# A change to a kernel

A Trainium2 kernel in raw Bass. Each change is traced through the code before it is run; then its result is given, and at the end why.

## The kernel

This version passes the check below. Parts that the changes do not touch are left out, as marked.

~~~python
from contextlib import ExitStack
import numpy as np
import concourse.bass as bass
from concourse import mybir
ALU = mybir.AluOpType
ACT = mybir.ActivationFunctionType
AX_X = mybir.AxisListType.X
F32 = mybir.dt.float32
F16 = mybir.dt.float16
BF16 = mybir.dt.bfloat16
EXP_AND_LN = 6
RMAX = bass.bass_isa.ReduceOp.max
P = 128
C = 64
W = 256
WP = W + 2
PATCH = 8
R = 8
KQ = 4 * C
KV = KQ + P
# ... lines 21 to 25 left out
GCOL = 64
ORDER = [0, 2, 1, 3]
TAPS = [(dr, dc) for dr in (-1, 0, 1) for dc in (-1, 0, 1)]
def strips_of_layer1(strips):
    return (strips + 1 + 3) // 4 * 4
def build_program(nc, A, NI, S):
    NS = NI * S
    ROWS = NS * R
# ... lines 34 to 42 stand in the diff
        def sb(name, shape, dt=F32):
            return ctx.enter_context(nc.sbuf_tensor(name, shape, dt))
        def sem(name):
            return ctx.enter_context(nc.semaphore(name))
        bank_pair = [ctx.enter_context(nc.psum_tensor(f"banks{i}", [P, 2, 512], F32)) for i in range(4)]
        bank = [bank_pair[i // 2][:, i % 2, :] for i in range(8)]
        gn_scale = sb("gn_scale", [P, 2, NI])
        gn_bias = sb("gn_bias", [P, 2, NI])
        pair_avg = sb("pair_avg", [P, P])
        bn_alpha = sb("bn_alpha", [P, 1])
        bn_shift = sb("bn_shift", [P, 1])
# ... lines 54 to 57 left out
        inv_wscale = sb("inv_wscale", [P, 1])
        dft = sb("dft", [P, P])
        idft = sb("idft", [P, P])
        imag_sign = sb("imag_sign", [P, 2])
        mean_w = sb("mean_w", [P, P])
        ln_wb = sb("ln_wb", [P, 2])
        proj_w = sb("proj_w", [P, C])
# ... lines 65 to 70 stand in the diff
                return ph.enter_context(nc.sbuf_tensor(name, shape, dt))
            wh = tsb("wh", [P, KV])
            w_dw = tsb("w_dw", [P, 9, KV])
            w_all = tsb("w_all", [P, 9, KV])
# ... lines 75 to 83 left out
            step = ph.enter_context(nc.semaphore("weight_step"))
            maxed = ph.enter_context(nc.semaphore("weight_max"))
            zeroed = ph.enter_context(nc.semaphore("zeros_made"))
            stored = ph.enter_context(nc.semaphore("zeros_stored"))
# ... lines 88 to 90 left out
            blk = ph.enter_context(nc.Block())
            loads = [(wh[:, 0:KQ], "wh"), (w_dw[:, :, 0:KQ], "w_dw"), (bh[:, 0:KQ], "b_hidden_rows"),
                     (bdw[:, 0:KQ], "w_dw_rows"), (bd[:, 0:KQ], "b_dw_rows"),
# ... lines 94 to 100 stand in the diff
                    sp.dma_start(v_rows.rearrange("k p -> p k"), A["v_vecs"]).then_inc(turned, 16)
                for dst, name in loads:
                    sp.dma_start(dst, A[name]).then_inc(loaded, 16)
# ... lines 104 to 106 left out
                for part in range(2):
# ... lines 108 to 111 left out
                sp.wait_ge(zeroed, 1)
                sp.dma_start(y1[:, 0:R, :], zrow[:, 0:R, :]).then_inc(stored, 16)
                n = 16
                for r0 in range(R + ROWS, Y1R, 18):
                    k = min(18, Y1R - r0)
                    sp.dma_start(y1[:, r0:r0 + k, :], zrow[:, 0:k, :]).then_inc(stored, 16)
# ... lines 118 to 120 left out
            def _(pool):
                for t in (bh, bdw, bd):
                    last = nc.gpsimd.memset(t[:, KQ:KV], 0.0)
                last.then_inc(v_cleared, 1)
                nc.gpsimd.memset(zrow[:], 0.0).then_inc(zeroed, 1)
# ... lines 126 to 128 left out
            def _(v):
                count = [0]
                def then(ins):
                    count[0] += 1
                    ins.then_inc(step, 1)
                    v.wait_ge(step, count[0])
                v.wait_ge(loaded, 16 * len(loads))
# ... lines 136 to 141 stand in the diff
                then(v.tensor_tensor(btap[:], btap[:], bd[:], ALU.add))
                then(v.scalar_tensor_tensor(w_dw[:], w_all[:], -1.0, w_all[:], ALU.mult, ALU.max))
                then(v.tensor_reduce(wmax[:, 0:1], w_dw[:].rearrange("p t o -> p (t o)"), AX_X, ALU.max))
                then(v.scalar_tensor_tensor(bh[:], btap[:], -1.0, btap[:], ALU.mult, ALU.max))
# ... lines 146 to 165 left out
        def group_norm_params(blk_sems, v, layer, mv, tmp):
            step, asked, answered, count = blk_sems
            def then(ins):
                count[0] += 1
                ins.then_inc(step, 1)
                v.wait_ge(step, count[0])
# ... lines 172 to 189 left out
        with ExitStack() as ph:
            CH = 2 * R
            NC = ROWS // (2 * CH)
            PER = NC // NI
            NST = CH * W // 512
            xc = ph.enter_context(nc.sbuf_tensor("xc", [P, 2, CH * W], F32))
            st = ph.enter_context(nc.sbuf_tensor("st", [P, NC, NST * 6], F32))
            mv = ph.enter_context(nc.sbuf_tensor("mv", [P, NI, 2], F32))
# ... lines 198 to 200 left out
            step = ph.enter_context(nc.semaphore("gn0_step"))
            asked = ph.enter_context(nc.semaphore("gn0_asked"))
            answered = ph.enter_context(nc.semaphore("gn0_answered"))
# ... lines 204 to 250 left out
            def tsb(name, shape, dt=F32):
                return ph.enter_context(nc.sbuf_tensor(name, shape, dt))
            def tsem(name):
                return ph.enter_context(nc.semaphore(name))
# ... lines 255 to 285 left out
            par_ready = tsem("par_ready")
# ... lines 287 to 336 left out
                def store(row, b):
                    for h in range(2):
                        sp.dma_start(y1[:, bass.ds(row, R), 2 * GCOL * h:2 * GCOL * h + 2 * GCOL],
                                     ys[b][C * h:C * h + C]).then_inc(y_stored[b], 16)
# ... lines 341 to 412 left out
                def conv(b, out, tile):
                    n = 0
                    def one(src, dc, w):
                        nonlocal n
                        px = src[:, 16 * tile + dc + 1:16 * tile + dc + 17, :].rearrange("p c r -> p (c r)")
                        r = pe.matmul(out, px, w, start=n == 0, stop=n == 13)
                        n += 1
                        return r
                    for t, (dr, dc) in enumerate(TAPS):
                        one(hi_lo[b][dr + 1], dc, w_hi[:, t, 0:KQ])
                    for j, dc in enumerate((-1, 0, 1)):
                        one(hi_pair[b], dc, w_lo_pair[:, j, 0:KQ])
                    one(hi_side[b], -1, w_lo_one[:, 0, 0:KQ])
                    return one(hi_ind[b], 0, w_lo_one[:, 1, 0:KQ])
# ... lines 427 to 507 left out
                def high_parts(s):
                    act.wait_ge(xn_masked, s + 1)
                    act.copy(hi_all[:, 1:W + 1, :], xn[:]).then_inc(hi_made, 1)
# ... lines 511 to 571 left out
                def params(s, b):
                    if not isinstance(s, int) or s >= 2:
                        v.wait_ge(xn_masked, s - 1)
                    v.tensor_copy(par[b][:], tab0[:, bass.ds(s, 1), :].rearrange("p a k -> p (a k)")).then_inc(par_ready, 1)
# ... lines 576 to 677 left out
        tab1 = sb("tab1", [P, N1 + 2, 10])
        wr = sb("wr", [P, P])
        with ExitStack() as ph:
            def tsb(name, shape, dt=F32):
                return ph.enter_context(nc.sbuf_tensor(name, shape, dt))
            def tsem(name):
                return ph.enter_context(nc.semaphore(name))
# ... lines 685 to 691 left out
            const = tsb("const", [P, NI])
            vecs = tsb("vecs", [P, 3])
            acc = tsb("acc", [P, 8])
            w_loaded = tsem("w_loaded")
# ... lines 696 to 698 left out
            step = tsem("gn1_step")
# ... lines 700 to 728 left out
            def _(pe):
# ... lines 730 to 734 left out
                def products(img, j, b, first):
                    i = img * (NQ // NI) + j
                    pe.wait_ge(y_loaded[b], i * 32 + 32)
                    for h in range(2):
# ... lines 739 to 741 left out
                        last = pe.matmul(bank[bk][:], wrs[:, img, :], yc[b][:, 2 * h:2 * h + 2, :].rearrange("p r w -> p (r w)"),
                                         start=True, stop=True)
                        last.then_inc(r_made, 1)
                for img in range(NI):
# ... lines 746 to 749 left out
                    if NQ // NI > j0:
                        with pe.Fori(j0, NQ // NI) as j:
                            for b in range(4):
                                products(img, j, b, False)
                pe.wait_ge(asked, 3)
                pe.matmul(bank[1][:, 0:2], half_avg[:], acc[:, 0:2], start=True, stop=True).then_inc(answered, 1)
            @blk.vector
            def _(v):
                PERI = 2 * NS // NI
                for i in range(NI):
# ... lines 760 to 767 stand in the diff
                last.then_inc(scaled, 1)
                with v.Fori(0, NQ) as i:
                    for b in range(4):
                        for h in range(2):
                            v.wait_ge(r_made, i * 8 + (2 * b + h + 1))
                            v.bn_stats(rst[:, bass.ds(i * 4 + b, 1), 6 * h:6 * h + 6].rearrange("p a k -> p (a k)"),
                                       bank[2 + 2 * (b % 2) + h][:]).then_inc(r_read, 1)
                v.wait_ge(r_read, 2 * NS)
                for i in range(NI):
                    last = v.bn_aggr(rmv[:, i, :], rst[:, S * i:S * i + S, :].rearrange("p a k -> p (a k)"))
# ... lines 778 to 796 left out
                for kind, src in ((0, gn_scale), (4, gn_bias)):
# ... lines 798 to 804 left out
                    then(v.memset(tab1[C:P, S:NS + 1:S, kind + 2:kind + 3], 0.0))
                    then(v.memset(tab1[0:C, S:NS + 1:S, kind + 3:kind + 4], 0.0))
        with ExitStack() as ph:
            def tsb(name, shape, dt=F32):
                return ph.enter_context(nc.sbuf_tensor(name, shape, dt))
            def tsem(name):
# ... lines 811 to 837 stand in the diff
            zeroed = tsem("zeroed1")
            par_ready = tsem("par1_ready")
            mid_normed = tsem("mid_normed")
            normed = tsem("normed")
# ... lines 842 to 874 stand in the diff
                if NB1 > 1:
                    with eng.Fori(1, NB1) as i:
                        body(i, False)
            @blk.sync
            def _(sp):
                def load_a(r, r1, b):
                    sp.dma_start(xa[b % 2][0:C], y1_by_parity[:, 1, bass.ds(r, 4), :]).then_inc(xa_loaded[b % 2], 16)
                    sp.dma_start(xa[b % 2][C:P], y1_by_parity[:, 0, bass.ds(r1, 4), :]).then_inc(xa_loaded[b % 2], 16)
                def load_b(r, b):
                    sp.dma_start(xb[b][0:C], y1_by_parity[:, 0, bass.ds(r, 5), :]).then_inc(xb_loaded[b], 16)
# ... lines 885 to 916 stand in the diff
            @blk.gpsimd
            def _(pool):
# ... lines 919 to 1149 stand in the diff
    out = {}
    m = np.arange(P)
    row, patch, col = m % 8, m // 64, m // 8 % 8
# ... lines 1153 to 1160 left out
    for f, (pt, u, w, kind) in enumerate(slots):
# ... lines 1162 to 1171 left out
    tab0 = np.ones((P, NS + 2, 6))
# ... lines 1173 to 1179 left out
    tab1 = np.zeros((P, N1 + 2, 10))
# ... lines 1181 to 1192 left out
    for part in range(2):
        for t, (dr, dc) in enumerate(TAPS):
# ... lines 1195 to 1215 left out
    NS, N1 = NI * S, strips_of_layer1(NI * S)
# ... lines 1217 to 1228 left out
    for part in range(2):
# ... lines 1230 to 1239 left out
    span, span_b, sel = np.zeros((P, P), x.dtype), np.zeros((P, 1), x.dtype), np.zeros((P, 9, P), np.float32)
    for part in (0, 64, 96):
# ... lines 1242 to 1250 left out
    for dc in range(3):
# ... lines 1252 to 1261 left out
    A, feeds = {}, {}
    for name, a in arrays.items():
        feeds[f"in_{name}_dram"] = a
        A[name] = nc.dram_tensor(f"in_{name}_dram", a.shape, mybir.dt.from_np(a.dtype), kind="ExternalInput").ap()
# ... lines 1266 to 1270 left out
~~~

## The check

Each version is built for the chip and then run in the instruction-level simulator with its race detector on. The run must end, and the outputs must be finite and agree with the reference within bounds. A version can fail by a data race, a semaphore race, a deadlock, NaN or inf, wrong values, a read of memory that it has not written, or a refusal by the build. The simulator fills memory that was never written with NaN and refuses most reads of bytes that still belong to an earlier tile.

## Change 1, to the kernel above

~~~diff
--- before.py
+++ after.py
@@ -34,9 +34,10 @@
     NG = NS * 4
     NB = NS // 2
     N1 = strips_of_layer1(NS)
-    Y1R = R * (N1 + 1) + 10
+    Y1R = R * (N1 + 2) + 10
     y1 = nc.dram_tensor("y1_scratch", (C, Y1R, W), F32, kind="Internal").ap()
     v_rows = nc.dram_tensor("v_rows_scratch", (11, P), F32, kind="Internal").ap()
+    k_stack = nc.dram_tensor("k_stack_scratch", (2, 4, 32, 3, 256), BF16, kind="Internal").ap()
     y1_by_parity = y1.rearrange("c (r two) w -> c two r w", two=2)
     out_by_parity = A["out"].rearrange("c (r two) w -> c two r w", two=2)
     with ExitStack() as ctx:
@@ -65,6 +66,7 @@
         proj_scale = sb("proj_scale", [P, C])
         proj_shift = sb("proj_shift", [P, C])
         b_proj = sb("b_proj", [P, 1])
+        y_shift = sb("y_shift", [P, 1])
         tab0 = sb("tab0", [P, NS + 2, 6])
         with ExitStack() as ph:
             def tsb(name, shape, dt=F32):
@@ -94,7 +96,7 @@
                      (b_sel[:], "b_sel"), (ln_wb[:], "ln_wb"), (proj_w[:], "w_projT"),
                      (wh[0:C, KQ:KV], "v_hiddenT"), (wh[C:P, KQ:KV], "v_hiddenT"),
                      (dft[:], "dft"), (idft[:], "idft"), (imag_sign[:], "imag_sign"),
-                     (mean_w[:], "mean_w"), (b_proj[:], "b_proj"), (tab0[:], "tab0"), (pair_avg[:], "pair_avg")]
+                     (mean_w[:], "mean_w"), (b_proj[:], "b_proj"), (y_shift[:], "conv_b"), (tab0[:], "tab0"), (pair_avg[:], "pair_avg")]
             @blk.sync
             def _(sp):
                 with nc.allow_non_contiguous_dma(reason="eleven short rows, once"):
@@ -136,6 +138,7 @@
                 v.wait_ge(v_loaded, 16 * 7)
                 then(v.tensor_scalar(proj_scale[:], proj_w[:], ln_wb[:, 0:1], None, ALU.mult))
                 then(v.tensor_scalar(proj_shift[:], proj_w[:], ln_wb[:, 1:2], None, ALU.mult))
+                then(v.tensor_tensor(b_proj[:], b_proj[:], y_shift[:], ALU.add))
                 for t in range(9):
                     then(v.tensor_tensor(w_all[:, t, :], w_dw[:, t, :], wh[:], ALU.mult))
                 then(v.tensor_tensor(btap[:], bh[:], bdw[:], ALU.mult))
@@ -760,8 +763,12 @@
                     last = v.bn_aggr(mv[:, i, :], y_stats[:, PERI * i:PERI * i + PERI, :].rearrange("p a k -> p (a k)"))
                 last.then_inc(step, 1)
                 v.wait_ge(step, 1)
-                count = [1]
+                v.tensor_scalar(mv[:, :, 0], mv[:, :, 0], y_shift[:, 0:1], None, ALU.subtract).then_inc(step, 1)
+                v.wait_ge(step, 2)
+                count = [2]
                 then = group_norm_params((step, asked, answered, count), v, 1, mv, tmp)
+                then(v.tensor_scalar(const[:], gn_scale[:, 1, :], y_shift[:, 0:1], None, ALU.mult))
+                then(v.tensor_tensor(gn_bias[:, 1, :], gn_bias[:, 1, :], const[:], ALU.subtract))
                 v.wait_ge(w_loaded, 64)
                 for i in range(NI):
                     last = v.tensor_scalar(wrs[:, i, :], wr[:], gn_scale[:, 1, i:i + 1], None, ALU.mult)
@@ -811,27 +818,27 @@
                 return ph.enter_context(nc.semaphore(name))
             xa = [tsb(f"xa{b}", [P, 4, W]) for b in range(2)]
             xb = [tsb(f"xb{b}", [P, 5, W]) for b in range(4)]
-            x_mid = [tsb(f"x_mid{b}", [P, 4, WP]) for b in range(2)]
+            x_mid = [tsb(f"x_mid{b}", [P, 4, WP]) for b in range(4)]
             x_up = [tsb(f"x_up{b}", [P, 4, WP]) for b in range(2)]
             x_down = [tsb(f"x_down{b}", [P, 4, WP]) for b in range(2)]
             par = [tsb(f"par1_{b}", [P, 10]) for b in range(4)]
             rn = tsb("rn", [P, 1024])
             prod = [tsb(f"prod{k}", [P, 1024]) for k in range(9)]
-            inv = tsb("inv", [P, 1024])
+            part_sum = tsb("part_sum", [P, 1024])
             ab = tsb("ab", [P, 1024])
             z = [tsb(f"z{b}", [P, 5, WP]) for b in range(2)]
-            pre = tsb("pre", [P, 1024])
-            ab2 = tsb("ab2", [P, 1024])
+            ab2 = [tsb(f"ab2_{b}", [P, 1024]) for b in range(2)]
             res = [tsb(f"res{b}", [P, 1024]) for b in range(2)]
-            kern = tsb("kern", [P, 1024])
-            kern_rest = tsb("kern_rest", [P, 1024])
-            kern_parts = [tsb(f"kern_parts{b}", [P, 1024], BF16) for b in range(2)]
+            k_parts = tsb("k_parts", [P, 3, 256], BF16)
+            k_rest = tsb("k_rest", [P, 256])
+            kern_parts = [tsb(f"kern_parts{b}", [P, 512], BF16) for b in range(4)]
             sel = tsb("sel", [P, 9, P], BF16)
             sel_f = tsb("sel_f", [P, 9, P])
-            span_w = tsb("span_w", [P, P])
+            span_w = tsb("span_w", [P, 32])
             span_b = tsb("span_b", [P, 1])
             conv_w = tsb("conv_w", [P, 6, P])
             conv_b = tsb("conv_b", [P, 1])
+            neg_b = tsb("neg_b", [P, 1])
             w_loaded = tsem("w1_loaded")
             xa_loaded = [tsem(f"xa_loaded{b}") for b in range(2)]
             xb_loaded = [tsem(f"xb_loaded{b}") for b in range(4)]
@@ -842,33 +849,36 @@
             r_done = tsem("r_done")
             rn_ready = tsem("rn_ready")
             kern_made = tsem("kern_made")
-            kern_copied = tsem("kern_copied")
+            high_made = tsem("high_made")
             rest_made = tsem("rest_made")
             second_made = tsem("second_made")
-            parts_ready = tsem("parts_ready")
+            third_made = tsem("third_made")
+            parts_stored = tsem("parts_stored")
+            parts_stacked = [tsem(f"parts_stacked{b}") for b in range(2)]
             sel_ready = tsem("sel_ready")
             kern_done = tsem("kern_done")
             prod_ready = tsem("prod_ready")
-            half_sum = tsem("half_sum")
             pool_step = tsem("pool_step")
-            sum_step = tsem("sum_step")
+            x_step = tsem("x_step")
             exp_step = tsem("exp_step")
             log_ready = tsem("log_ready")
             z_written = tsem("z_written")
             row_copied = tsem("row_copied")
             z_ready = tsem("z_ready")
             conv_done = [tsem(f"conv_done{h}") for h in range(2)]
-            conv_copied = [tsem(f"conv_copied{h}") for h in range(2)]
             exp2_step = tsem("exp2_step")
             log2_ready = tsem("log2_ready")
-            resid_added = tsem("resid_added")
+            resid_added = [tsem(f"resid_added{h}") for h in range(2)]
             out_ready = tsem("out_ready")
             out_stored = [tsem(f"out_stored{b}") for b in range(2)]
             blk = ph.enter_context(nc.Block())
             b_kern = (bank_pair[0], bank_pair[1])
-            b_r = bank_pair[2]
-            b_c = bank_pair[3]
+            b_x = bank_pair[2]
+            b_c = (bank[6], bank[7])
+            b_r = bank[7]
             flat = lambda t: t[:].rearrange("p a b -> p (a b)")
+            by_half = lambda t: t.rearrange("p (w f) -> p w f", w=2)
+            by_row = lambda t: t.rearrange("p (r w) -> p r w", w=W)
             NB1 = N1 // 4
             def run1(eng, body):
                 body(0, True)
@@ -885,32 +895,61 @@
                     sp.dma_start(xb[b][C:P], y1_by_parity[:, 1, bass.ds(r, 5), :]).then_inc(xb_loaded[b], 16)
                 def store(r, b):
                     for h in range(2):
-                        sp.dma_start(out_by_parity[:, h, bass.ds(r, 4), :],
-                                     res[b % 2][C * h:C * h + C].rearrange("p (r w) -> p r w", w=W)).then_inc(out_stored[b % 2], 16)
+                        sp.dma_start(out_by_parity[:, h, bass.ds(r, 4), :], by_row(res[b][C * h:C * h + C]))\
+                            .then_inc(out_stored[b], 16)
+                def stack_parts(made, b):
+                    sp.wait_ge(third_made, made)
+                    sp.dma_start(k_stack[b % 2].rearrange("q j p f -> (q j) p f"), k_parts[:]).then_inc(parts_stored, 16)
+                def stack_back(h, b):
+                    for p in range(3):
+                        sp.dma_start(by_half(kern_parts[b][C * h + 18 * p:C * h + 18 * p + 18]),
+                                     k_stack[b % 2, 2 * h:2 * h + 2, 0:18, p, :].rearrange("w j f -> j w f")).then_inc(parts_stacked[b % 2], 16)
                 def body(i, first):
                     for k in range(4):
-                        to, of, of1 = (i * 16 + n for n in (4 * (k - 2), 4 * (k + 2), 4 * (k + 2) + 1))
-                        strips_normed, strips_out = i * 4 + (k + 1), i * 4 + (k - 1)
+                        to, of, of_a, of_a1 = (i * 16 + n for n in (4 * (k - 3), 4 * (k + 2), 4 * (k + 3), 4 * (k + 3) + 1))
+                        normed_before, made, given = i * 4 + (k + 2), i * 4 + (k + 3), i * 4 + (k - 1)
+                        given_out, stored = i * 4 + (k - 2), i * 64 + 16 * (k + 3)
                         if not first:
-                            to, of, of1 = sp.snap(to), sp.snap(of), sp.snap(of1)
-                            strips_normed, strips_out = sp.snap(strips_normed), sp.snap(strips_out)
-                        if first and k < 2:
-                            sp.wait_ge(normed, strips_normed)
-                        else:
-                            sp.wait_ge(resid_added, strips_out)
-                        load_a(of, of1, (k + 2) % 4)
+                            to, of, of_a, of_a1 = (sp.snap(n) for n in (to, of, of_a, of_a1))
+                            normed_before, made, given = (sp.snap(n) for n in (normed_before, made, given))
+                            given_out, stored = sp.snap(given_out), sp.snap(stored)
+                        sp.wait_ge(mid_normed, normed_before)
+                        load_a(of_a, of_a1, (k + 1) % 2)
+                        if not (first and k < 3):
+                            sp.wait_ge(out_ready, given_out)
+                            store(to, (k + 1) % 2)
+                        stack_parts(made, k)
+                        sp.wait_ge(parts_stored, stored)
+                        stack_back(0, (k + 2) % 4)
+                        if not (first and k < 2):
+                            sp.wait_ge(resid_added[1], given)
+                        stack_back(1, (k + 2) % 4)
                         load_b(of, (k + 2) % 4)
-                        if not (first and k < 2):
-                            sp.wait_ge(out_ready, strips_out)
-                            store(to, (k - 2) % 4)
-                for dst, name in ((span_w[:], "span_w"), (span_b[:], "span_b"), (sel_f[:], "sel"), (conv_w[:], "conv_w"), (conv_b[:], "conv_b")):
-                    sp.dma_start(dst, A[name]).then_inc(w_loaded, 16)
+                sp.wait_ge(zeroed, 2)
+                for p in range(3):
+                    for h in range(2):
+                        sp.dma_start(sel_f[C * h + 18 * p:C * h + 18 * p + 18], A["sel"][0:18]).then_inc(w_loaded, 16)
+                for dst, name in ((conv_w[:], "conv_w"), (conv_b[:], "conv_b"), (span_w[:], "span_w")):
+                    sp.dma_start(dst, A[name][:, 0:32] if name == "span_w" else A[name]).then_inc(w_loaded, 16)
+                for q in range(4):
+                    sp.dma_start(span_b[32 * q:32 * q + 18], A["span_b"][0:18]).then_inc(w_loaded, 16)
                 for u in range(2):
                     load_a(4 * u, 4 * u + 1, u)
                     load_b(4 * u, u)
+                for u in range(2):
+                    if u == 0:
+                        sp.wait_ge(mid_normed, 1)
+                        load_a(8, 9, 0)
+                    stack_parts(u + 1, u)
+                    sp.wait_ge(parts_stored, 16 * u + 16)
+                    for h in range(2):
+                        stack_back(h, u)
                 run1(sp, body)
                 for b in range(2):
-                    sp.wait_ge(out_stored[b], 32 * ((N1 - 2) // 2))
+                    sp.wait_ge(out_stored[b], 32 * ((N1 - 2 - b) // 2))
+                for b in range(2):
+                    sp.wait_ge(parts_stacked[b], 96 * (N1 // 2 + 1))
+                sp.wait_ge(xa_loaded[0], 32 * (N1 // 2 + 2))
                 sp.wait_ge(xa_loaded[1], 32 * (N1 // 2 + 1))
                 sp.wait_ge(xb_loaded[0], 32 * (N1 // 4 + 1))
                 sp.wait_ge(xb_loaded[1], 32 * (N1 // 4 + 1))
@@ -919,231 +958,274 @@
                 for t in x_mid + x_up + x_down + z:
                     last = nc.gpsimd.memset(t[:], 0.0)
                 last.then_inc(zeroed, 1)
-                for t in kern_parts:
+                for t in kern_parts + [sel_f, span_b]:
                     last = nc.gpsimd.memset(t[:], 0.0)
                 last.then_inc(zeroed, 1)
                 def body(i, first):
                     for k in range(4):
-                        for n in range(5):
+                        for n in range(6):
                             pool.wait_ge(prod_ready, i * 36 + (9 * k + n + 2))
+                            if n == 0 and not (first and k == 0):
+                                pool.wait_ge(x_step, i * 8 + 2 * k)
                             if n:
-                                pool.wait_ge(pool_step, i * 16 + (4 * k + n))
-                            ins = nc.gpsimd.tensor_tensor(prod[0][:], prod[0][:], prod[n + 1][:], ALU.add)
-                            ins.then_inc(pool_step if n < 4 else half_sum, 1)
+                                pool.wait_ge(pool_step, i * 24 + (6 * k + n))
+                            nc.gpsimd.tensor_tensor(part_sum[:], prod[0][:] if n == 0 else part_sum[:], prod[n + 1][:], ALU.add)\
+                                .then_inc(pool_step, 1)
                         if not (first and k < 2):
-                            pool.wait_ge(conv_copied[0], i * 4 + (k - 1))
-                            pool.wait_ge(conv_copied[1], i * 4 + (k - 1))
-                            if not (first and k < 4):
-                                pool.wait_ge(out_stored[k % 2], (i * 4 + (k - 2) - k % 2 - 2) * 16 + 32)
-                            nc.gpsimd.tensor_tensor(res[k % 2][:], pre[:], flat(xb[(k - 2) % 4])[:, 0:1024], ALU.add)\
-                                .then_inc(resid_added, 1)
-                            pool.wait_ge(resid_added, i * 4 + (k - 1))
+                            pool.wait_ge(resid_added[0], i * 4 + (k - 1))
+                            pool.wait_ge(resid_added[1], i * 4 + (k - 1))
                             pool.wait_ge(log2_ready, i * 4 + (k - 1))
-                            nc.gpsimd.tensor_tensor(res[k % 2][:], res[k % 2][:], ab2[:], ALU.add).then_inc(out_ready, 1)
+                            nc.gpsimd.tensor_tensor(res[k % 2][:], res[k % 2][:], ab2[k % 2][:], ALU.add).then_inc(out_ready, 1)
                 run1(pool, body)
             @blk.tensor
             def _(pe):
-                def r_product(u, b, h, before):
-                    if h == 0:
-                        pe.wait_ge(mid_normed, u + 1)
-                        if before:
-                            pe.wait_ge(kern_copied, u + 0)
-                    pe.matmul(b_r[:, h, :], wr[:], x_mid[b][:, 2 * h:2 * h + 2, 1:W + 1], start=True, stop=True)\
-                        .then_inc(r_done, 1)
-                def weights(u, h):
-                    if h == 0:
-                        pe.wait_ge(rn_ready, u + 1)
-                    pe.matmul(b_r[:, h, :], span_w[:], rn[:, 512 * h:512 * h + 512], start=True, stop=True)\
-                        .then_inc(kern_made, 1)
-                def conv(k, h, products):
+                def select(n, b, j):
+                    for h in range(2):
+                        px = slice(C * h, C * h + C)
+                        last = pe.matmul(b_kern[j % 2][:, h, :], sel[px, n, :], kern_parts[b][px, :], start=True, stop=True)
+                    last.then_inc(kern_done, 1)
+                def r_product(b, h):
+                    pe.matmul(b_r[:], wr[:], x_mid[b][:, 2 * h:2 * h + 2, 1:W + 1], start=True, stop=True).then_inc(r_done, 1)
+                def weights():
+                    for q in range(4):
+                        last = pe.matmul(b_r[32 * q:32 * q + 32, 0:256], span_w[:], rn[:, 256 * q:256 * q + 256],
+                                         start=True, stop=True)
+                    last.then_inc(kern_made, 1)
+                def conv(b, h, products):
                     for n in products:
                         j, dc = n // 3, n % 3
-                        last = pe.matmul(b_c[:, h, :], conv_w[:, n, :], z[k % 2][:, 2 * h + j:2 * h + j + 2, dc:dc + W],
+                        last = pe.matmul(b_c[h][:], conv_w[:, n, :], z[b][:, 2 * h + j:2 * h + j + 2, dc:dc + W],
                                          start=n == 0, stop=n == 5)
                     if n == 5:
                         last.then_inc(conv_done[h], 1)
                 def body(i, first):
                     for k in range(4):
-                        pe.wait_ge(parts_ready, i * 4 + (k + 1))
-                        for n in range(9):
-                            if not (first and 9 * k + n < 2):
+                        b = k % 2
+                        any_1, any_2 = not (first and k < 1), not (first and k < 2)
+                        if any_2:
+                            conv(b, 1, (2, 3))
+                        for n in range(1, 9):
+                            if not (first and k == 0 and n < 2):
                                 pe.wait_ge(prod_ready, i * 36 + (9 * k + n - 1))
-                            for h in range(2):
-                                last = pe.matmul(b_kern[(9 * k + n) % 2][:, h, :], sel[:, n, :],
-                                                 kern_parts[k % 2][:, 512 * h:512 * h + 512], start=True, stop=True)
-                            last.then_inc(kern_done, 1)
-                            if n < 5 and not (first and k < 2):
-                                conv(k - 2, 1, (n + 1,))
-                            if n in (4, 5):
-                                r_product(i * 4 + (k + 1), (k + 1) % 2, n - 4, True)
-                            if n >= 7:
-                                weights(i * 4 + (k + 1), n - 7)
-                        if not (first and k == 0):
-                            pe.wait_ge(z_ready, i * 4 + k)
-                            if not (first and k == 1):
-                                pe.wait_ge(conv_copied[0], i * 4 + (k - 1))
-                            conv(k - 1, 0, range(6))
-                            if not (first and k == 1):
-                                pe.wait_ge(conv_copied[1], i * 4 + (k - 1))
-                            conv(k - 1, 1, (0,))
-                pe.wait_ge(w_loaded, 80)
+                            select(n, k, 9 * k + n)
+                            if n == 1 and any_2:
+                                conv(b, 1, (4, 5))
+                            if n == 3:
+                                pe.wait_ge(mid_normed, i * 4 + (k + 3))
+                                if any_2:
+                                    pe.wait_ge(resid_added[1], i * 4 + (k - 1))
+                                else:
+                                    pe.wait_ge(rest_made, i * 4 + (k + 2))
+                                r_product((k + 2) % 4, 0)
+                            if n == 4:
+                                pe.wait_ge(rn_ready, i * 8 + (2 * k + 5))
+                                r_product((k + 2) % 4, 1)
+                            if n == 6:
+                                pe.wait_ge(rn_ready, i * 8 + (2 * k + 6))
+                                weights()
+                            if n == 7 and any_1:
+                                pe.wait_ge(z_ready, i * 4 + k)
+                                if any_2:
+                                    pe.wait_ge(resid_added[0], i * 4 + (k - 1))
+                                conv(1 - b, 0, (0, 1, 2))
+                            if n == 8 and any_1:
+                                conv(1 - b, 0, (3, 4, 5))
+                        pe.wait_ge(prod_ready, i * 36 + (9 * k + 8))
+                        pe.wait_ge(parts_stacked[(k + 1) % 2], i * 192 + (48 * (k + 1 - (k + 1) % 2) + 96))
+                        select(0, (k + 1) % 4, 9 * k + 9)
+                        if any_1:
+                            pe.wait_ge(rest_made, i * 4 + (k + 3))
+                            conv(1 - b, 1, (0, 1))
+                pe.wait_ge(w_loaded, 16 * 13)
                 pe.wait_ge(sel_ready, 1)
-                for h in range(2):
-                    r_product(0, 0, h, False)
-                for h in range(2):
-                    weights(0, h)
+                for u in range(2):
+                    pe.wait_ge(mid_normed, u + 1)
+                    if u:
+                        pe.wait_ge(rest_made, u)
+                    r_product(u, 0)
+                    pe.wait_ge(rn_ready, 2 * u + 1)
+                    r_product(u, 1)
+                    pe.wait_ge(rn_ready, 2 * u + 2)
+                    weights()
+                pe.wait_ge(parts_stacked[0], 96)
+                select(0, 0, 0)
                 run1(pe, body)
             @blk.scalar
             def _(act):
+                def params(u, b):
+                    act.copy(par[b][:], tab1[:, bass.ds(u, 1), :].rearrange("p a k -> p (a k)")).then_inc(par_ready, 1)
                 def norm(u, b, src, s0, dst, col):
                     p = par[b]
-                    act.activation(dst[b % 2][:, 0:3, 1:W + 1], src[:, s0:s0 + 3, :], ACT.Identity,
+                    act.activation(dst[:, 0:3, 1:W + 1], src[:, s0:s0 + 3, :], ACT.Identity,
                                    bias=p[:, 4:5], scale=p[:, 0:1])
-                    return act.activation(dst[b % 2][:, 3, 1:W + 1], src[:, s0 + 3, :], ACT.Identity,
+                    return act.activation(dst[:, 3, 1:W + 1], src[:, s0 + 3, :], ACT.Identity,
                                           bias=p[:, 4 + col:5 + col], scale=p[:, col:col + 1])
                 def norm_mid(u, b, before):
                     act.wait_ge(xa_loaded[b % 2], (u - b % 2) * 16 + 32)
                     act.wait_ge(par_ready, u + 1)
                     if before:
-                        act.wait_ge(prod_ready, (u - 1) * 9)
-                        act.wait_ge(r_done, (u - 1) * 2)
-                    norm(u, b, xa[b % 2], 0, x_mid, 1).then_inc(mid_normed, 1)
+                        act.wait_ge(prod_ready, (u - 3) * 9)
+                    norm(u, b, xa[b % 2], 0, x_mid[b], 1).then_inc(mid_normed, 1)
                 def norm_up(u, b):
                     act.wait_ge(xb_loaded[b], (u - b) * 8 + 32)
-                    norm(u, b, xb[b], 0, x_up, 2)
+                    if not isinstance(u, int) or u >= 2:
+                        act.wait_ge(prod_ready, (u - 1) * 9)
+                    norm(u, b, xb[b], 0, x_up[b % 2], 2)
                 def norm_down(u, b):
-                    norm(u, b, xb[b], 1, x_down, 3).then_inc(normed, 1)
+                    norm(u, b, xb[b], 1, x_down[b % 2], 3).then_inc(normed, 1)
+                def z_abs(i, k, any_before):
+                    act.wait_ge(x_step, i * 8 + 2 * k)
+                    if any_before:
+                        act.wait_ge(z_written, i * 4 + (k - 1))
+                    act.activation(ab[:], flat(b_x), ACT.Abs).then_inc(exp_step, 1)
+                def z_log(i, k):
+                    act.wait_ge(exp_step, i * 8 + (2 * k - 1))
+                    act.activation(ab[:], ab[:], ACT.Exp, scale=-1.0).then_inc(exp_step, 1)
+                    act.wait_ge(exp_step, i * 8 + 2 * k)
+                    act.activation(ab[:], ab[:], ACT.Ln, bias=1.0).then_inc(log_ready, 1)
                 def edge_rows(i, k):
                     b, masks = (k - 1) % 2, par[(k - 1) % 4][:, 8:10]
                     act.wait_ge(z_written, i * 4 + k)
                     act.activation(z[1 - b][:, 0, 1:W + 1], z[b][:, 4, 1:W + 1], ACT.Copy, scale=masks[:, 0:1]).then_inc(row_copied, 1)
                     act.wait_ge(row_copied, i * 4 + k)
                     act.activation(z[b][:, 4, 1:W + 1], z[b][:, 4, 1:W + 1], ACT.Copy, scale=masks[:, 1:2]).then_inc(z_ready, 1)
-                def second_parts(u, b):
+                def bn_relu(u, h):
+                    act.wait_ge(r_done, u * 2 + (h + 1))
+                    if h == 0 and not (isinstance(u, int) and u == 0):
+                        act.wait_ge(kern_made, u + 0)
+                    act.activation(rn[:, 512 * h:512 * h + 512], b_r[:], ACT.Relu, bias=bn_shift[:, 0:1],
+                                   scale=bn_alpha[:, 0:1]).then_inc(rn_ready, 1)
+                def high_parts(u, before):
+                    act.wait_ge(kern_made, u + 1)
+                    if before:
+                        act.wait_ge(parts_stored, u * 16)
+                    act.activation(k_parts[:, 0, :], b_r[:, 0:256], ACT.Identity, bias=span_b[:, 0:1]).then_inc(high_made, 1)
+                def second_parts(u):
                     act.wait_ge(rest_made, u + 1)
-                    act.copy(kern_parts[b][C:P], kern_rest[C:P]).then_inc(second_made, 1)
-                def bn_relu(u, before):
-                    act.wait_ge(r_done, u * 2 + 2)
-                    if before:
-                        act.wait_ge(kern_made, u * 2)
-                    act.activation(rn[:], flat(b_r), ACT.Relu, bias=bn_shift[:, 0:1],
-                                   scale=bn_alpha[:, 0:1]).then_inc(rn_ready, 1)
-                def weights_copy(u, b, before):
-                    act.wait_ge(kern_made, u * 2 + 2)
-                    if before:
-                        act.wait_ge(rest_made, u + 0)
-                    if not isinstance(u, int) or u >= 2:
-                        act.wait_ge(kern_done, (u - 1) * 9)
-                    act.activation(kern[:], flat(b_r), ACT.Identity, bias=span_b[:, 0:1])
-                    act.activation(kern_parts[b][:], flat(b_r), ACT.Identity, bias=span_b[:, 0:1]).then_inc(kern_copied, 1)
-                def conv_copy(i, k, h):
-                    act.wait_ge(conv_done[h], i * 4 + (k - 1))
-                    part = slice(512 * h, 512 * h + 512)
-                    act.activation(ab2[:, part], b_c[:, h, :], ACT.Abs, bias=conv_b[:, 0:1]).then_inc(exp2_step, 1)
-                    act.activation(pre[:, part], b_c[:, h, :], ACT.Relu, bias=conv_b[:, 0:1]).then_inc(conv_copied[h], 1)
+                    act.copy(k_parts[:, 1, :], k_rest[:]).then_inc(second_made, 1)
+                def conv_abs(v, b, h, ring_used):
+                    act.wait_ge(conv_done[h], v + 1)
+                    if ring_used:
+                        act.wait_ge(out_ready, v - 1)
+                    act.activation(ab2[b][:, 512 * h:512 * h + 512], b_c[h][:], ACT.Abs, bias=conv_b[:, 0:1]).then_inc(exp2_step, 1)
+                def conv_log(i, k):
+                    act.wait_ge(exp2_step, i * 12 + (3 * (k - 2) + 2))
+                    act.activation(ab2[k % 2][:], ab2[k % 2][:], ACT.Exp, scale=-1.0).then_inc(exp2_step, 1)
+                    act.wait_ge(exp2_step, i * 12 + (3 * (k - 2) + 3))
+                    act.activation(ab2[k % 2][:], ab2[k % 2][:], ACT.Ln, bias=1.0).then_inc(log2_ready, 1)
                 def body(i, first):
                     for k in range(4):
-                        if not (first and k == 0):
-                            act.wait_ge(sum_step, i * 12 + 3 * k)
-                            if not (first and k == 1):
-                                act.wait_ge(z_written, i * 4 + (k - 1))
-                            act.activation(ab[:], inv[:], ACT.Abs).then_inc(exp_step, 1)
-                            act.wait_ge(exp_step, i * 8 + (2 * k - 1))
-                            act.activation(ab[:], ab[:], ACT.Exp, scale=-1.0).then_inc(exp_step, 1)
-                            act.wait_ge(exp_step, i * 8 + 2 * k)
-                            act.activation(ab[:], ab[:], ACT.Ln, bias=1.0).then_inc(log_ready, 1)
+                        any_1, any_2 = not (first and k < 1), not (first and k < 2)
                         u1, b1 = i * 4 + (k + 1), (k + 1) % 4
-                        norm_mid(u1, b1, not (first and k == 0))
+                        u2, b2 = i * 4 + (k + 2), (k + 2) % 4
+                        params(u2, b2)
+                        norm_mid(u2, b2, not (first and k < 2))
+                        if any_1:
+                            z_abs(i, k, any_2)
+                        if any_2:
+                            conv_abs(i * 4 + (k - 2), k % 2, 1, False)
+                        if any_1:
+                            z_log(i, k)
+                        bn_relu(u2, 0)
                         norm_up(u1, b1)
-                        if not (first and k == 0):
+                        bn_relu(u2, 1)
+                        if any_1:
                             edge_rows(i, k)
-                        bn_relu(u1, True)
                         norm_down(u1, b1)
-                        if not (first and k < 2):
-                            if not (first and k == 2):
-                                act.wait_ge(out_ready, i * 4 + (k - 2))
-                            conv_copy(i, k, 0)
-                        weights_copy(u1, (k + 1) % 2, True)
-                        if not (first and k < 2):
-                            conv_copy(i, k, 1)
-                        second_parts(u1, (k + 1) % 2)
-                        if not (first and k < 2):
-                            act.wait_ge(exp2_step, i * 12 + (3 * (k - 1) - 1))
-                            act.activation(ab2[:], ab2[:], ACT.Exp, scale=-1.0).then_inc(exp2_step, 1)
-                            act.wait_ge(exp2_step, i * 12 + 3 * (k - 1))
-                            act.activation(ab2[:], ab2[:], ACT.Ln, bias=1.0).then_inc(log2_ready, 1)
+                        high_parts(u2, True)
+                        second_parts(u2)
+                        if any_2:
+                            conv_log(i, k)
+                        if any_1:
+                            conv_abs(i * 4 + (k - 1), (k + 1) % 2, 0, not (first and k < 3))
                 act.add_instruction(mybir.InstLoadActFuncSet(name=nc.get_next_instruction_name(),
                                                              act_func_set_id=EXP_AND_LN, engine=mybir.EngineType.Activation, ins=[], outs=[]))
                 act.wait_ge(zeroed, 2)
-                act.wait_ge(w_loaded, 80)
+                act.wait_ge(w_loaded, 16 * 13)
+                params(0, 0)
+                params(1, 1)
                 norm_mid(0, 0, False)
+                norm_mid(1, 1, False)
                 norm_up(0, 0)
                 norm_down(0, 0)
-                bn_relu(0, False)
-                weights_copy(0, 0, False)
-                second_parts(0, 0)
+                for u in range(2):
+                    bn_relu(u, 0)
+                    bn_relu(u, 1)
+                    high_parts(u, u > 0)
+                    second_parts(u)
                 run1(act, body)
             @blk.vector
             def _(v):
-                def params(u, b):
-                    if not isinstance(u, int) or u >= 4:
-                        v.wait_ge(normed, u - 3)
-                        v.wait_ge(z_ready, u - 3)
-                    v.tensor_copy(par[b][:], tab1[:, bass.ds(u, 1), :].rearrange("p a k -> p (a k)")).then_inc(par_ready, 1)
-                def z_finish(i, k, third):
+                def add_to_x(of):
+                    v.tensor_tensor(flat(b_x), flat(b_x), of[:], ALU.add).then_inc(x_step, 1)
+                def z_finish(i, k, any_before):
                     b = (k - 1) % 2
                     v.wait_ge(log_ready, i * 4 + k)
-                    if third:
+                    if any_before:
+                        v.wait_ge(conv_done[0], i * 4 + (k - 1))
+                    if not (isinstance(i, int) and k < 3):
                         v.wait_ge(conv_done[1], i * 4 + (k - 2))
-                    if not (isinstance(i, int) and k == 1):
-                        v.wait_ge(conv_done[0], i * 4 + (k - 1))
-                    v.scalar_tensor_tensor(z[b][:, 1:5, 1:W + 1], inv[:].rearrange("p (r w) -> p r w", w=W), 0.0,
-                                           ab[:].rearrange("p (r w) -> p r w", w=W), ALU.max, ALU.add).then_inc(z_written, 1)
-                def rest(u, b):
-                    v.wait_ge(kern_copied, u + 1)
-                    v.tensor_tensor(kern_rest[C:P], kern[C:P], kern_parts[b][C:P], ALU.subtract).then_inc(rest_made, 1)
-                def third_parts(u, b):
+                    v.scalar_tensor_tensor(z[b][:, 1:5, 1:W + 1], by_row(flat(b_x)), 0.0, by_row(ab[:]),
+                                           ALU.max, ALU.add).then_inc(z_written, 1)
+                def rest(u):
+                    v.wait_ge(high_made, u + 1)
+                    if not (isinstance(u, int) and u == 0):
+                        v.wait_ge(third_made, u + 0)
+                    v.scalar_tensor_tensor(k_rest[:], b_r[:, 0:256], span_b[:, 0:1], k_parts[:, 0, :], ALU.add, ALU.subtract)\
+                        .then_inc(rest_made, 1)
+                def third_parts(u):
                     v.wait_ge(second_made, u + 1)
-                    v.tensor_tensor(kern_parts[b][96:P], kern_rest[96:P], kern_parts[b][96:P], ALU.subtract).then_inc(parts_ready, 1)
+                    v.tensor_tensor(k_parts[:, 2, :], k_rest[:], k_parts[:, 1, :], ALU.subtract).then_inc(third_made, 1)
+                def residual(i, k, age, h):
+                    b, rb = (k - age) % 2, (k - age) % 4
+                    strip = i * 4 + (k - age)
+                    part = slice(512 * h, 512 * h + 512)
+                    if h:
+                        v.wait_ge(exp2_step, i * 12 + (3 * (k - age) + 2))
+                    else:
+                        v.wait_ge(exp2_step, i * 12 + (3 * (k - age) + 1))
+                        if not (isinstance(i, int) and k - age < 2):
+                            v.wait_ge(out_stored[b], (strip - 2 - b) * 16 + 32)
+                    v.wait_ge(xb_loaded[rb], (strip - rb) * 8 + 32)
+                    v.scalar_tensor_tensor(res[b][:, part], b_c[h][:], neg_b[:, 0:1], flat(xb[rb])[:, part],
+                                           ALU.max, ALU.add).then_inc(resid_added[h], 1)
                 def body(i, first):
                     for k in range(4):
                         b = k % 2
+                        any_1, any_2 = not (first and k < 1), not (first and k < 2)
                         for n, (dr, dc) in enumerate(TAPS):
-                            src = {-1: x_up, 0: x_mid, 1: x_down}[dr][b]
+                            src = {-1: x_up[b], 0: x_mid[k], 1: x_down[b]}[dr]
                             v.wait_ge(kern_done, i * 36 + (9 * k + n + 1))
                             if n == 0:
                                 v.wait_ge(normed, i * 4 + (k + 1))
-                            if n == 0 and not (first and k == 0):
-                                v.wait_ge(sum_step, i * 12 + 3 * k)
-                            if n < 6 and not (first and k == 0):
-                                v.wait_ge(half_sum, i * 4 + k)
-                            v.tensor_tensor(prod[n][:].rearrange("p (r w) -> p r w", w=W),
-                                            flat(b_kern[(9 * k + n) % 2]).rearrange("p (r w) -> p r w", w=W),
-                                            src[:, :, 1 + dc:1 + dc + W], ALU.mult).then_inc(prod_ready, 1)
-                            if n == 2 and not (first and k == 0):
-                                z_finish(i, k, not (first and k < 3))
-                            if n == 3:
-                                params(i * 4 + (k + 2), (k + 2) % 4)
-                        for n, (a, c) in enumerate(((prod[6], prod[7]), (inv, prod[8]), (inv, prod[0]))):
-                            if n == 0:
-                                v.wait_ge(prod_ready, i * 36 + (9 * k + 9))
-                                if not (first and k == 0):
-                                    v.wait_ge(z_written, i * 4 + k)
-                            else:
-                                v.wait_ge(sum_step, i * 12 + (3 * k + n))
-                            if n == 1:
-                                rest(i * 4 + (k + 1), (k + 1) % 2)
-                            if n == 2:
-                                third_parts(i * 4 + (k + 1), (k + 1) % 2)
-                                v.wait_ge(half_sum, i * 4 + (k + 1))
-                            v.tensor_tensor(inv[:], a[:], c[:], ALU.add).then_inc(sum_step, 1)
-                v.wait_ge(zeroed, 1)
-                v.wait_ge(w_loaded, 80)
+                            if n < 7 and any_1:
+                                v.wait_ge(pool_step, i * 24 + (6 * (k - 1) + max(n, 1)))
+                            to = flat(b_x) if n == 7 else prod[n][:]
+                            v.tensor_tensor(by_row(to), by_row(flat(b_kern[(9 * k + n) % 2])), src[:, :, 1 + dc:1 + dc + W],
+                                            ALU.mult).then_inc(prod_ready, 1)
+                            if n == 0 and any_1:
+                                v.wait_ge(x_step, i * 8 + (2 * k - 1))
+                                v.wait_ge(pool_step, i * 24 + 6 * k)
+                                add_to_x(part_sum)
+                            if n == 2 and any_2:
+                                residual(i, k, 2, 1)
+                            if n == 4 and any_1:
+                                z_finish(i, k, any_2)
+                            if n == 6:
+                                rest(i * 4 + (k + 2))
+                        v.wait_ge(prod_ready, i * 36 + (9 * k + 9))
+                        add_to_x(prod[8])
+                        third_parts(i * 4 + (k + 2))
+                        if any_1:
+                            residual(i, k, 1, 0)
+                v.wait_ge(zeroed, 2)
+                v.wait_ge(w_loaded, 16 * 13)
                 nc.vector.tensor_copy(sel[:], sel_f[:]).then_inc(sel_ready, 1)
-                params(0, 0)
-                params(1, 1)
-                rest(0, 0)
-                third_parts(0, 0)
+                v.tensor_scalar(neg_b[:], conv_b[:], -1.0, None, ALU.mult).then_inc(sel_ready, 1)
+                v.wait_ge(sel_ready, 2)
+                for u in range(2):
+                    rest(u)
+                    third_parts(u)
                 run1(v, body)
 def shape_constants(NI, S):
     NS, N1 = NI * S, strips_of_layer1(NI * S)
~~~

### Trace

1. Diff by hunk.
- `Y1R` grows by R rows; `k_stack` is a new DRAM scratch (2,4,32,3,256) in bf16.
- `y_shift` is a new tile, loaded from `conv_b` and added into `b_proj`.
- The second group norm subtracts `y_shift` from the mean and corrects `gn_bias` through `const`.
- Tiles: `x_mid` has 4, `ab2` 2, `kern_parts` 4 of 512; `part_sum`, `k_parts`, `k_rest`, `neg_b` are new; `span_w` is 32 wide.
- PSUM: `b_x` is banks 4 and 5, `b_c` banks 6 and 7, and `b_r` is bank 7.
- All five engine bodies are rewritten.

2. Is the algebra of the shift right? y1 now holds y+b. `max(b_c, neg_b)` plus xb gives max(c,-b)+b+y = max(c+b,0)+y, and `ab2` adds log(1+exp(-|c+b|)). Norm: scale*(y+b) + bias - scale*b is unchanged, as the two `then` lines make it. `step` goes 1, 2, and `count = [2]` follows. The lines producing y_stats and using `const` later are left out; printed lines show no conflict.

3. Bounds of y1 in row pairs. Last trip, k=3: `of_a` = 4(N1-4)+24 = 4N1+8, and the second load covers 4N1+9 to 4N1+12. Y1R/2 = 4(N1+2)+5 = 4N1+13, so it ends exactly inside. `load_b` ends at 4N1+8. `params` reaches u = N1+1, the last of N1+2 entries.

4. Stores. The last is strip N1-4, giving N1-3 stores. With NS=64 as an example, N1=68 and strips 0 to 64 are written, NS+1 of them. xb row 8s is image row 8s-8, so strips 1 to 64 hold the image. Final waits: b=0 gives 66//2=33, b=1 gives 65//2=32; the even and odd strips number 33 and 32. This needs NS to be a multiple of 4; the sizes are not printed.

5. Setup loads. 6 of `sel`, 3 named and 4 of `span_b` give 13, and every wait uses 16*13. `sel_f` and `span_b` are cleared before, and SP waits `zeroed` 2. `kern_parts` rows 54 to 63 of each half are zeros, and so are the matching `sel` rows, so no NaN enters.

6. Kernel round trip. `weights()` puts pixels 256q at partitions 32q. `stack_back(h)` takes q=2h, 2h+1 into partitions 64h+18p, matching `select`, which reads 64 partitions per half into bank h. These are two row tiles on two different banks. Output start 96 is a legal column tile by the Trainium skill's TensorE page, which allows 0/32/64/96.

7. `parts_stacked` values. Strip s adds 96 to its parity. PE waits 48*(s-s%2)+96: s=1 gives 96, s=4 gives 288, s=5 gives 288. Strip 4 is the third even one, 3*96=288. Can strip s+2 add early? Its stack_back follows `third_made` for s+2, at the end of vector step s, after `kern_done` for strip s and hence after PE's wait. The same chain frees `k_stack[s%2]` and `kern_parts`. `high_parts(u)` waits `parts_stored` u*16, so `k_parts` is not overwritten while being stored.

8. Bank 7 is shared by conv half 1 and `b_r`. At step k PE issues products 2..5 for strip k-2, ACT reads in `conv_abs`, and vector reads after `exp2_step` 3(k-2)+2. PE then waits `resid_added[1]` k-1 before `r_product`. Half 1 waits `rn_ready` 2k+5, weights wait 2k+6, ACT's high part waits `kern_made` k+3, and vector `rest` waits `high_made`. The next conv half 1 waits `rest_made` k+3. For k=0 and 1 the else branch waits `rest_made` 2 and 3. No accumulation group is split by another start in that bank.

9. Bank 6: conv half 0 of strip k-1 waits `resid_added[0]` k-1, strip k-2's read. Banks 4 and 5: product 7 writes, product 8 and then part_sum are added, ACT reads at `x_step` 2k, and vector returns at n=4 behind `log_ready`. The add has one PSUM input, as the skill's PSUM page requires.

10. Pool sums products 0..6 in six adds. Vector reuses prod[n] after `pool_step` 6(k-1)+max(n,1), the exact add that reads it. `part_sum` is rewritten after `x_step` 2k. The last add waits `pool_step` 6k. Product 8 is read with `prod_ready` 9k+9 waited.

11. Rings. `norm_mid(u)` waits (u-3)*9, covering strip u-4 in x_mid. `norm_up(u)` waits (u-1)*9, covering strip u-2, and norm_down follows it. par[(k+2)%4] was last read by `edge_rows` one step earlier on the same queue; ACT has since waited `rest_made`, which hangs on its own later `high_made`. xa: `mid_normed` k+2 frees strip k+1. xb: `resid_added[1]` k-1 frees strip k-2. res: strip 2 waits 32, strip 3 with b=1 waits (3-2-1)*16+32=32. ab2: `out_ready` v-1 covers strip v-2.

12. z. `z_finish` waits `conv_done[0]` k-1, so row 0 of the other buffer is free for `edge_rows`. `conv_done[1]` k-2 covers strip k-3, the last reader of z[b]. Half 1 of strip k-2 reads rows 2..4 of the other buffer only.

13. Is there a cycle in a middle step k? PE's n=3 needs `resid_added[1]` after vector n=2, whose `kern_done` 9k+3 PE has already given. ACT reaches `conv_abs` after `x_step` 2k, set at n=0. PE n=6 needs relu half 1, after `norm_up`, which needs 9k. Vector's `rest` at n=6 needs `high_parts`, behind `edge_rows`, fed by vector n=4. `third_parts` needs `second_made`, fed by `rest`. The last residual needs `conv_abs(k-1, 0)`, behind `conv_log` and PE n=8; n=8 needs product 6, issued already. Store of strip k-3 needs `out_ready` k-2 from pool step k-1. No cycle appears.

14. Setup: SP reloads xa[0] after `mid_normed` 1; `r_product(1,0)` waits `rest_made` 1. Drains: xa[0] holds strips 0..N1+2 even, N1/2+2; stacks N1/2+1 per parity. Both agree. More `snap` calls on SP may cost registers; the Trainium skill does not say how many exist.

15. Weighing: no fault was found. The riskiest new access is `b_r` inside conv's bank 7, closed by `pe.wait_ge(resid_added[1], i * 4 + (k - 1))` and `pe.wait_ge(rest_made, i * 4 + (k + 3))`. Residual risk lies in unseen lines and in builder limits. The forecast is a pass.

Verdict before the run: it passes the check (chance of passing: 77 in 100).

### Result

The version passed the check. It also gave the right result on a Trainium2 chip.

## Why change 1 passed

A near version failed with a semaphore race:

~~~text
SemaphoreRace: The program ends on core 0 but no engine of the core is ordered after these semaphore increments. Wait for each on core 0 before the program ends (a plain Pool drain also waits for Pool's own DMAs):
  semaphore $184 parts_stacked: SP (I-4161) (incremented it to 12784), SP (I-4162) (incremented it to 12800), SP (I-4163) (incremented it to 12816), 2 more, and last SP (I-4166) (incremented it to 12864)
~~~

From that version to this one (the hunks that bear on the fault; 2 others are left out):

~~~diff
--- before.py
+++ after.py
@@ -855,5 +855,5 @@
             third_made = tsem("third_made")
             parts_stored = tsem("parts_stored")
-            parts_stacked = tsem("parts_stacked")
+            parts_stacked = [tsem(f"parts_stacked{b}") for b in range(2)]
             sel_ready = tsem("sel_ready")
             kern_done = tsem("kern_done")
@@ -898,24 +898,20 @@
                         sp.dma_start(out_by_parity[:, h, bass.ds(r, 4), :], by_row(res[b][C * h:C * h + C]))\
                             .then_inc(out_stored[b], 16)
-                def stack_parts(made, read):
+                def stack_parts(made, b):
                     sp.wait_ge(third_made, made)
-                    if read is not None:
-                        sp.wait_ge(parts_stacked, read)
-                    sp.dma_start(k_stack.rearrange("q j p f -> (q j) p f"), k_parts[:]).then_inc(parts_stored, 16)
-                def stack_back(stored, b):
-                    sp.wait_ge(parts_stored, stored)
-                    for h in range(2):
-                        for p in range(3):
-                            sp.dma_start(by_half(kern_parts[b][C * h + 18 * p:C * h + 18 * p + 18]),
-                                         k_stack[2 * h:2 * h + 2, 0:18, p, :].rearrange("w j f -> j w f")).then_inc(parts_stacked, 16)
+                    sp.dma_start(k_stack[b % 2].rearrange("q j p f -> (q j) p f"), k_parts[:]).then_inc(parts_stored, 16)
+                def stack_back(h, b):
+                    for p in range(3):
+                        sp.dma_start(by_half(kern_parts[b][C * h + 18 * p:C * h + 18 * p + 18]),
+                                     k_stack[b % 2, 2 * h:2 * h + 2, 0:18, p, :].rearrange("w j f -> j w f")).then_inc(parts_stacked[b % 2], 16)
                 def body(i, first):
                     for k in range(4):
                         to, of, of_a, of_a1 = (i * 16 + n for n in (4 * (k - 3), 4 * (k + 2), 4 * (k + 3), 4 * (k + 3) + 1))
                         normed_before, made, given = i * 4 + (k + 2), i * 4 + (k + 3), i * 4 + (k - 1)
-                        given_out, stored, read = i * 4 + (k - 2), i * 64 + 16 * (k + 3), i * 384 + 96 * (k + 2)
+                        given_out, stored = i * 4 + (k - 2), i * 64 + 16 * (k + 3)
                         if not first:
                             to, of, of_a, of_a1 = (sp.snap(n) for n in (to, of, of_a, of_a1))
                             normed_before, made, given = (sp.snap(n) for n in (normed_before, made, given))
-                            given_out, stored, read = sp.snap(given_out), sp.snap(stored), sp.snap(read)
+                            given_out, stored = sp.snap(given_out), sp.snap(stored)
                         sp.wait_ge(mid_normed, normed_before)
                         load_a(of_a, of_a1, (k + 1) % 2)
@@ -923,9 +919,11 @@
                             sp.wait_ge(out_ready, given_out)
                             store(to, (k + 1) % 2)
+                        stack_parts(made, k)
+                        sp.wait_ge(parts_stored, stored)
+                        stack_back(0, (k + 2) % 4)
                         if not (first and k < 2):
                             sp.wait_ge(resid_added[1], given)
+                        stack_back(1, (k + 2) % 4)
                         load_b(of, (k + 2) % 4)
-                        stack_parts(made, read)
-                        stack_back(stored, (k + 2) % 4)
                 sp.wait_ge(zeroed, 2)
                 for p in range(3):
@@ -943,9 +941,13 @@
                         sp.wait_ge(mid_normed, 1)
                         load_a(8, 9, 0)
-                    stack_parts(u + 1, 96 * u if u else None)
-                    stack_back(16 * u + 16, u)
+                    stack_parts(u + 1, u)
+                    sp.wait_ge(parts_stored, 16 * u + 16)
+                    for h in range(2):
+                        stack_back(h, u)
                 run1(sp, body)
                 for b in range(2):
                     sp.wait_ge(out_stored[b], 32 * ((N1 - 2 - b) // 2))
+                for b in range(2):
+                    sp.wait_ge(parts_stacked[b], 96 * (N1 // 2 + 1))
                 sp.wait_ge(xa_loaded[0], 32 * (N1 // 2 + 2))
                 sp.wait_ge(xa_loaded[1], 32 * (N1 // 2 + 1))
@@ -1030,5 +1032,5 @@
                                 conv(1 - b, 0, (3, 4, 5))
                         pe.wait_ge(prod_ready, i * 36 + (9 * k + 8))
-                        pe.wait_ge(parts_stacked, i * 384 + (96 * k + 192))
+                        pe.wait_ge(parts_stacked[(k + 1) % 2], i * 192 + (48 * (k + 1 - (k + 1) % 2) + 96))
                         select(0, (k + 1) % 4, 9 * k + 9)
                         if any_1:
~~~

The easiest place to break was the end of the `k_stack` round trip. The near version's total, 12864 = 96 × 134, covers strips 0 to 133, so N1 is 132. Its last PE wait was `i * 384 + (96 * k + 192)`; at i=32, k=3 it is 12768. The last `stack_parts` also waited only for `read` = 12768. The six increments 12784 to 12864, from strip 133's `stack_back`, therefore had no waiter, and these are the six the message lists. The message states the rule: some engine of the core must be ordered after each of these DMA increments before the program ends.

Now `parts_stacked` has one semaphore per parity. The last PE waits are `parts_stacked[1]` at 6336 (k=2) and `parts_stacked[0]` at 6432 (k=3). Strip 133 is odd, so its last 96 would again be unseen by PE. `sp.wait_ge(parts_stacked[b], 96 * (N1 // 2 + 1))` waits for 6432 on both and closes it.

Within the loop, two strips of one parity never mix. Strip s+2's reads follow `third_made`, which vector reaches after `kern_done` for strip s, and PE has passed its wait before that.

The trace in hindsight. Step 14 decided it: stacks "N1/2+1 per parity" is 67, so 6432, the exact total. Step 7 holds on recount: 96, 288, 288 for strips 1, 4, 5. The last step ranked bank 7 as the riskiest access, while the near version fell at the drain; step 14 had counted that drain but did not say that PE stops at 6336 on the odd semaphore. Step 2 rested partly on left-out lines, and step 4 on an example size, NS=64; the message gives N1=132. The result settles the doubts about left-out lines and about the added `snap` registers for this build. The chip run also gave the right result.

To carry over. When a loop prefetches strips past the last one consumed, compare each DMA semaphore's final total with the largest value any engine waits for, per parity if it is split, and check that a closing wait covers the difference.
